# Completion signalling of the per-buffer edge-list gathers in the fused adjacency build of a three-layer GNN kernel

A Trainium2 kernel in raw Bass, reviewed for correctness before it was run.

## The reference

~~~python
import numpy as np
import jax
import jax.numpy as jnp
def _softmax(x, axis=-1):
    return jax.nn.softmax(x, axis=axis)
def _gelu(x):
    return jax.nn.gelu(x, approximate=True)
def _silu(x):
    return jax.nn.silu(x)
def _sigmoid(x):
    return jax.nn.sigmoid(x)
def _layernorm(x, axis=-1, eps=1e-05):
    m = jnp.mean(x, axis=axis, keepdims=True)
    v = jnp.var(x, axis=axis, keepdims=True)
    return (x - m) / jnp.sqrt(v + eps)
def _scatter_add(tgt, idx, src, axis=0):
    return tgt.at[idx].add(src)
def _segment_sum(src, seg, n):
    return jax.ops.segment_sum(src, seg, n)
kernel_name = 'mk_gnn_resnorm_d2_gnn_r16_fe7fdb'
def setup_inputs(seed: int=0):
    np.random.seed(seed)
    _w = jnp.asarray
    def _rec_inputs():
        import jax
        import jax.numpy as jnp
        _gk = jax.random.key(seed)
        x = -0.0003713 + 1 * jax.random.normal(jax.random.fold_in(_gk, 1), (6250, 128), jnp.float32)
        src = jax.random.randint(jax.random.fold_in(_gk, 2), (200000,), 0, 6250, jnp.int32)
        dst = jax.random.randint(jax.random.fold_in(_gk, 3), (200000,), 0, 6250, jnp.int32)
        _o = jnp.argsort(dst, stable=True)
        src = src[_o]
        dst = dst[_o]
        edge_weight = jax.random.uniform(jax.random.fold_in(_gk, 12), (200000,), jnp.float32, 0.0, 0.999999)
        return (x, src, dst, edge_weight)
    x, src, dst, edge_weight = _rec_inputs()
    def _L0_gnn_setup():
        import jax, jax.numpy as jnp
        import numpy as np
        N = 6250
        E = 100000
        H = 128
        L = 3
        def _gru_cell(m, h, w_ih, w_hh, b_ih, b_hh):
            gi = m @ w_ih.T + b_ih
            gh = h @ w_hh.T + b_hh
            i_r, i_z, i_n = jnp.split(gi, 3, axis=-1)
            h_r, h_z, h_n = jnp.split(gh, 3, axis=-1)
            r = jax.nn.sigmoid(i_r + h_r)
            zg = jax.nn.sigmoid(i_z + h_z)
            n = jnp.tanh(i_n + r * h_n)
            return (1.0 - zg) * n + zg * h
        key = jax.random.key(seed)
        ks = jax.random.split(key, 8)
        z = jax.random.normal(ks[0], (N, H), dtype=jnp.float32)
        edge_index = jax.random.randint(ks[1], (2, E), 0, N, dtype=jnp.int64)
        edge_weight = jax.random.uniform(ks[2], (E,), dtype=jnp.float32)
        s = 1.0 / np.sqrt(H)
        weight = jax.random.uniform(ks[3], (L, H, H), minval=-s, maxval=s, dtype=jnp.float32)
        w_ih = jax.random.uniform(ks[4], (3 * H, H), minval=-s, maxval=s, dtype=jnp.float32)
        w_hh = jax.random.uniform(ks[5], (3 * H, H), minval=-s, maxval=s, dtype=jnp.float32)
        b_ih = jax.random.uniform(ks[6], (3 * H,), minval=-s, maxval=s, dtype=jnp.float32)
        b_hh = jax.random.uniform(ks[7], (3 * H,), minval=-s, maxval=s, dtype=jnp.float32)
        return {'z': z, 'edge_weight': edge_weight, 'weight': weight, 'w_ih': w_ih, 'w_hh': w_hh, 'b_ih': b_ih, 'b_hh': b_hh, 'edge_index': edge_index}
    _L0_gnn_all = _L0_gnn_setup()
    _L0_gnn_in = {k: v for k, v in _L0_gnn_all.items() if k in ('weight', 'w_ih', 'w_hh', 'b_ih', 'b_hh')}
    del _L0_gnn_all
    def _L1_gnn_setup():
        import jax, jax.numpy as jnp
        import numpy as np
        N_NODES = 6250
        N_EDGES = 100000
        D = 128
        NUM_LAYERS = 3
        def _gin_layer(x, src, dst, W, b):
            agg = jax.ops.segment_sum(x[src], dst, num_segments=N_NODES)
            h = (x + agg) @ W.T + b
            return jax.nn.relu(h)
        key = jax.random.key(seed)
        ks = jax.random.split(key, 2 + 2 * NUM_LAYERS)
        x = jax.random.normal(ks[0], (N_NODES, D), dtype=jnp.float32)
        edge_index = jax.random.randint(ks[1], (2, N_EDGES), 0, N_NODES, dtype=jnp.int64)
        scale = 1.0 / np.sqrt(D)
        inp = {'x': x, 'edge_index': edge_index}
        for i in range(NUM_LAYERS):
            inp[f'W{i}'] = jax.random.uniform(ks[2 + 2 * i], (D, D), dtype=jnp.float32, minval=-scale, maxval=scale)
            inp[f'b{i}'] = jax.random.uniform(ks[3 + 2 * i], (D,), dtype=jnp.float32, minval=-scale, maxval=scale)
        return inp
    _L1_gnn_all = _L1_gnn_setup()
    _L1_gnn_in = {k: v for k, v in _L1_gnn_all.items() if k in ('W0', 'b0', 'W1', 'b1', 'W2', 'b2')}
    del _L1_gnn_all
    return {'x': x, 'src': src, 'dst': dst, 'edge_weight': edge_weight, 'L0_gnn_weight': _L0_gnn_in['weight'], 'L0_gnn_w_ih': _L0_gnn_in['w_ih'], 'L0_gnn_w_hh': _L0_gnn_in['w_hh'], 'L0_gnn_b_ih': _L0_gnn_in['b_ih'], 'L0_gnn_b_hh': _L0_gnn_in['b_hh'], 'L1_gnn_W0': _L1_gnn_in['W0'], 'L1_gnn_b0': _L1_gnn_in['b0'], 'L1_gnn_W1': _L1_gnn_in['W1'], 'L1_gnn_b1': _L1_gnn_in['b1'], 'L1_gnn_W2': _L1_gnn_in['W2'], 'L1_gnn_b2': _L1_gnn_in['b2']}
def reference(x, src, dst, edge_weight, L0_gnn_weight, L0_gnn_w_ih, L0_gnn_w_hh, L0_gnn_b_ih, L0_gnn_b_hh, L1_gnn_W0, L1_gnn_b0, L1_gnn_W1, L1_gnn_b1, L1_gnn_W2, L1_gnn_b2):
    import jax
    import jax.numpy as jnp
    def _L0_gnn_ref(z, edge_weight, weight, w_ih, w_hh, b_ih, b_hh, edge_index):
        import jax, jax.numpy as jnp
        import numpy as np
        N = 6250
        E = 100000
        H = 128
        L = 3
        def _gru_cell(m, h, w_ih, w_hh, b_ih, b_hh):
            gi = m @ w_ih.T + b_ih
            gh = h @ w_hh.T + b_hh
            i_r, i_z, i_n = jnp.split(gi, 3, axis=-1)
            h_r, h_z, h_n = jnp.split(gh, 3, axis=-1)
            r = jax.nn.sigmoid(i_r + h_r)
            zg = jax.nn.sigmoid(i_z + h_z)
            n = jnp.tanh(i_n + r * h_n)
            return (1.0 - zg) * n + zg * h
        src = edge_index[0]
        dst = edge_index[1]
        x = z
        for l in range(L):
            m = x @ weight[l]
            msg = m[src] * edge_weight[:, None]
            agg = jax.ops.segment_sum(msg, dst, num_segments=N)
            x = _gru_cell(agg, x, w_ih, w_hh, b_ih, b_hh)
        return x
    def _L1_gnn_ref(x, edge_index, W0, b0, W1, b1, W2, b2):
        import jax, jax.numpy as jnp
        import numpy as np
        N_NODES = 6250
        N_EDGES = 100000
        D = 128
        NUM_LAYERS = 3
        def _gin_layer(x, src, dst, W, b):
            agg = jax.ops.segment_sum(x[src], dst, num_segments=N_NODES)
            h = (x + agg) @ W.T + b
            return jax.nn.relu(h)
        src, dst = (edge_index[0], edge_index[1])
        for W, b in ((W0, b0), (W1, b1), (W2, b2)):
            x = _gin_layer(x, src, dst, W, b)
        return x
    edge_index = jnp.stack([src, dst])
    x = _layernorm(x + _L0_gnn_ref(x, edge_weight, L0_gnn_weight, L0_gnn_w_ih, L0_gnn_w_hh, L0_gnn_b_ih, L0_gnn_b_hh, edge_index), axis=-1)
    x = _layernorm(x + _L1_gnn_ref(x, edge_index, L1_gnn_W0, L1_gnn_b0, L1_gnn_W1, L1_gnn_b1, L1_gnn_W2, L1_gnn_b2), axis=-1)
    return x
_drawn_inputs = setup_inputs
def setup_inputs(seed=0):
    import zlib
    import numpy as np
    out = dict(_drawn_inputs(seed))
    spreads = {}
    factors = {'L1_gnn_b0': 3.709, 'L1_gnn_b1': 34.591, 'L1_gnn_b2': 200.0}
    for name, (base, spread) in spreads.items():
        noise = np.random.default_rng([zlib.crc32(name.encode()), seed]).standard_normal(out[name].shape)
        drawn = base * np.exp(spread * noise) if base else spread * noise
        out[name] = jnp.asarray(drawn.astype(out[name].dtype))
    for name, factor in factors.items():
        out[name] = (out[name] * factor).astype(out[name].dtype)
    return out
~~~

## The kernel before

This version failed with a semaphore race:

~~~text
SemaphoreRace: DVE (I-10745) waits for semaphore $162 s_near >= 16, which can be met by Pool (I-775) (incremented it to 16) and also by Pool (I-789) (incremented it to 32): on hardware the wait may pass after either.
~~~

Parts that the change does not touch are left out, as marked.

~~~python
from contextlib import ExitStack
import concourse.bass as bass
from concourse import mybir
F32 = mybir.dt.float32
I32 = mybir.dt.int32
I16 = mybir.dt.int16
F16 = mybir.dt.float16
BF16 = mybir.dt.bfloat16
ALU = mybir.AluOpType
ACT = mybir.ActivationFunctionType
P = 128
N_NODES = 6250
N_EDGES = 200000
N_LAYERS = 3
EPS = 1e-5
NORM_BOUND = 12.0
TINY = 2.0 ** -100
EXPONENT = 0x7F800000
MAGNITUDE = 0x7FFFFFFF
ONE_EXP = 1 << 23
BIAS = 127
HALF_TOP = 14
TILES = -(-N_NODES // P)
NODES = TILES * P
FULL = N_NODES // P
TAIL = N_NODES - FULL * P
GROUPS = 14
GW = NODES // GROUPS
SUB = GW // 4
PARTS = GW // SUB
STRIPS = NODES // SUB
WIDE = TILES + 1
ROW = TILES * SUB
SIZE = STRIPS * P * ROW
SLAB_TILES = [(0, 13), (13, 25), (25, 37), (37, 49)]
SLABS = len(SLAB_TILES)
SH = 13
HALF_TILES = [(0, 25), (25, 49)]
HALVES = len(HALF_TILES)
HH = 25
WIN = 2
SLOTS = P
SHARE = SLOTS // WIN
OWN = SHARE - 1
LANES = 112
GATHERS = NODES // WIN // LANES
WINDOWS = GATHERS * LANES
FOREIGN = P
LEAP = 336
REACH = 416
LEAPS = -(-N_EDGES // LEAP)
LAST_LEAP = (N_EDGES - REACH) // LEAP
assert LAST_LEAP * LEAP + REACH == N_EDGES and REACH >= LEAP + SHARE
AHEAD_SPANS = 4
BATCH = 8
BUFS = 2
UNIT = 4
UNITS = BATCH // UNIT
WPARTS = 3
KINDS = 1 + WPARTS
SPAN = WIN * LANES
STRIP_BATCHES = SUB // WIN // BATCH
STRIPS_PER_GATHER = SPAN // SUB
BATCHES = STRIPS_PER_GATHER * STRIP_BATCHES
GATES_AT = 1
FIRST_BATCH = 1
PAIRS = GROUPS // 2
PT = TILES // PAIRS
PAIR_CHUNKS = [(0, 4), (4, PT)]
OUT_CHUNKS = [(0, 3), (3, PT)]
Y_BANKS = [0, 1, 6, 7] * 3 + [2, 3]
EB = 125
BLOCKS = N_EDGES // EB
CHUNK = 4
CHUNKS = [(c, min(CHUNK, TILES - c)) for c in range(0, TILES, CHUNK)]
NC = len(CHUNKS)
def gnn_program(nc, x, src, dst, firsts, nodes, edges, edge_weight, gnn_w, w_ih, w_hh, b_ih, b_hh,
                W0, b0, W1, b1, W2, b2, out):
    ctx = ExitStack()
    with ctx:
        def sb(name, shape, dt=F32):
            return ctx.enter_context(nc.sbuf_tensor(name, shape, dt))
        def sem(name):
            return ctx.enter_context(nc.semaphore(name))
        adj_w = nc.dram_tensor("adj_w", [SIZE + P], F32).ap()
        adj_c = nc.dram_tensor("adj_c", [SIZE + P], F32).ap()
        adj_h = nc.dram_tensor("adj_h", [SIZE], F16).ap()
        x_keep = nc.dram_tensor("x_keep", [P, NODES], F32).ap()
# ... lines 89 to 97 left out
        Y = sb("Y", [P, TILES, P])
# ... lines 99 to 167 left out
        src_r, dst_r = fallback(0, I32), fallback(1, I32)
        w_r, same, both, junk = (fallback(i) for i in range(2, 6))
        tjunk = fallback(6, F32, STRIPS - 1)
        ps = ctx.enter_context(nc.psum_tensor("ps", [P, 8, 512], F32))
        s_bases = sem("s_bases")
        s_const = sem("s_const")
        s_in = sem("s_in")
        s_zfill = sem("s_zfill")
        s_zero = sem("s_zero")
        s_ld = [sem(f"s_ld{i}") for i in range(5)]
        s_bv = sem("s_bv")
        s_scw = sem("s_scw")
        s_scc = sem("s_scc")
        s_scattered = sem("s_scattered")
        s_slab = [sem(f"s_slab{s}") for s in range(SLABS)]
        s_used = sem("s_used")
        s_setp = sem("s_setp")
        s_warm = sem("s_warm")
        s_pad = sem("s_pad")
        s_xt = sem("s_xt")
        s_wt = sem("s_wt")
        s_brz = sem("s_brz")
        s_yp0 = sem("s_yp0")
        s_ye0 = sem("s_ye0")
        s_yp1 = sem("s_yp1")
        s_ye1 = sem("s_ye1")
        s_keep = sem("s_keep")
        s_kept = sem("s_kept")
        s_yp = sem("s_yp")
        s_ye = sem("s_ye")
        s_agg = sem("s_agg")
        s_evac = sem("s_evac")
        s_gate = sem("s_gate")
        s_rz = sem("s_rz")
        s_gv = sem("s_gv")
        s_n = sem("s_n")
        s_cur = sem("s_cur")
        s_sum = sem("s_sum")
        s_mean = sem("s_mean")
        s_cent = sem("s_cent")
        s_sq = sem("s_sq")
        s_var = sem("s_var")
        s_std = sem("s_std")
        s_rec = sem("s_rec")
        s_spread = sem("s_spread")
        s_norm = sem("s_norm")
        s_res = sem("s_res")
        s_outp = sem("s_outp")
        s_outa = sem("s_outa")
        s_sc = sem("s_sc")
        s_bnd = sem("s_bnd")
        s_yh = sem("s_yh")
        s_mark = sem("s_mark")
        s_tops = sem("s_tops")
        s_out = sem("s_out")
        s_first = sem("s_first")
        s_pv = sem("s_pv")
        s_leap = sem("s_leap")
        s_index = sem("s_index")
        s_near = sem("s_near")
        s_steps = sem("s_steps")
        s_take = sem("s_take")
        s_wsrc = sem("s_wsrc")
        s_own = sem("s_own")
        s_key = sem("s_key")
        s_cov = sem("s_cov")
        s_found = sem("s_found")
        s_flag = sem("s_flag")
        s_sum0 = sem("s_sum0")
        s_flip0 = sem("s_flip0")
        s_stat0 = sem("s_stat0")
        s_std0 = sem("s_std0")
        s_norm0 = sem("s_norm0")
        s_flip1 = sem("s_flip1")
        s_add1 = sem("s_add1")
        s_stat1 = sem("s_stat1")
        s_std1 = sem("s_std1")
        s_norm1 = sem("s_norm1")
        s_colp = sem("s_colp")
        s_cola = sem("s_cola")
        s_colv = sem("s_colv")
        s_hot = sem("s_hot")
        s_zero_hot = sem("s_zero_hot")
        s_bmm = sem("s_bmm")
        s_bev = sem("s_bev")
        s_sw = [sem(f"s_sw{i}") for i in range(2 * STRIPS_PER_GATHER)]
        s_sh = [sem(f"s_sh{b}") for b in range(STRIPS_PER_GATHER)]
        s_fagg = sem("s_fagg")
        s_fev = sem("s_fev")
        s_fgate = sem("s_fgate")
        s_frz = sem("s_frz")
        s_fgv = sem("s_fgv")
        s_fn = sem("s_fn")
        s_slab_h = [sem(f"s_slab_h{i}") for i in range(2 * HALVES)]
        s_used_h = sem("s_used_h")
        s_act = sem("s_act")
        s_mark_dve = sem("s_mark_dve")
        s_mark_pool = sem("s_mark_pool")
        s_mark_pe = sem("s_mark_pe")
        GV = 5
        EV = 2
        BV = 23
        N_IN = 17
        N_CONST = 16
        AHEAD = 2
        KEY_STEPS = 6
        INDEX_STEPS = 3
        OWN_TILES = 4
        COL_STEPS = 2 * WPARTS
        HOT = 2 + WPARTS
        KEYS_AT, STEPS_AT, LEAPS_AT = 2, 4, 10
        TRANSPOSE_AT = 8
        FETCH_AT = 6, 9
        NEAR_AT = 12
        OWN_STEPS = 3
        RZ_AT, MIX_AT, TANH_AT, BLEND_AT = 2, 5, 5, 8
        START = 1
        FREE = 2
        SC = 9
        SC_FIRST = SC + 2
        STAT = 2 * PT + 2
        STAT1_AT = [0, 8, 18]
        STAT1 = 18
        LAST_ACT = 5
# ... lines 292 to 302 left out
        ROWS = 3
# ... lines 304 to 333 left out
        AGG_BANK, COLUMN_BANK, RZ_BANK, IH_BANK = 4, 5, 6, 7
# ... lines 335 to 458 left out
                    sp.wait_ge(s_outa, j + 1)
                    if c < FULL:
                        sp.dma_start(out[c * P:(c + n) * P, :].rearrange("(t p) f -> p t f", p=P), out_buf[:, c:c + n, :])\
                          .then_inc(s_out, 16)
                    else:
                        sp.dma_start(out[FULL * P:N_NODES, :], out_buf[0:TAIL, FULL, :]).then_inc(s_out, 16)
                sp.wait_ge(s_out, 16 * NC)
        @block.gpsimd
        def _(pool):
            pool.iota(bases[:, :, :], pattern=[[1, WIN], [SPAN, GATHERS + AHEAD_SPANS]], base=0, channel_multiplier=WIN,
                      allow_small_or_imprecise_dtypes=True).then_inc(s_bases, 1)
            pool.memset(ident[:, :], 0.0).then_inc(s_const, 1)
            pool.memset(earlier[:, :], 1.0).then_inc(s_const, 1)
            pool.wait_ge(s_const, 2)
            pool.affine_select(out=ident[:, :], in_=ident[:, :], compare_op=ALU.not_equal, fill=1.0,
                               base=0, pattern=[[-1, P]], channel_multiplier=1).then_inc(s_const, 1)
            pool.affine_select(out=earlier[:, :], in_=earlier[:, :], compare_op=ALU.is_gt, fill=0.0,
                               base=0, pattern=[[-1, EB]], channel_multiplier=1).then_inc(s_const, 1)
            pool.iota(thresholds[:, :], pattern=[[SUB, STRIPS - 1]], base=SUB, channel_multiplier=0,
                      allow_small_or_imprecise_dtypes=True).then_inc(s_const, 1)
            pool.iota(row_id[:, :], pattern=[[0, 1]], base=0, channel_multiplier=1,
                      allow_small_or_imprecise_dtypes=True).then_inc(s_const, 1)
            pool.memset(eps_t[:, :], EPS).then_inc(s_const, 1)
            pool.memset(averager[:, :], 1.0 / P).then_inc(s_const, 1)
            pool.memset(row_averager[:, 0:GROUPS - 1], 0.0).then_inc(s_const, 1)
            pool.memset(row_averager[:, GROUPS - 1:GROUPS], 1.0 / P).then_inc(s_const, 1)
            pool.memset(row_averager[:, GROUPS:GROUPS - 1 + P], 0.0).then_inc(s_const, 1)
            pool.memset(x_tops[:, :], NORM_BOUND).then_inc(s_const, 1)
            pool.iota(iota_lo[:, :], pattern=[[1, P]], base=0, channel_multiplier=0,
                      allow_small_or_imprecise_dtypes=True).then_inc(s_const, 1)
            pool.iota(iota_key[:, :], pattern=[[1, WIDE]], base=-FOREIGN, channel_multiplier=0,
                      allow_small_or_imprecise_dtypes=True).then_inc(s_const, 1)
            pool.memset(ones[:, :], 1.0).then_inc(s_const, 1)
            pool.iota(own_i[:, :, :], pattern=[[1, WIN], [WIN * LANES, GATHERS]], base=0, channel_multiplier=WIN)\
                .then_inc(s_const, 1)
            pool.memset(own_key[:, :, GATHERS:GATHERS + 1], 0.0).then_inc(s_const, 1)
            pool.memset(own_lo[:, :, GATHERS:GATHERS + 1], 0.0).then_inc(s_const, 1)
            def add_own(t, par):
                pool.tensor_copy(stage(weights_now), weights_of(par)).then_inc(s_own, 1)
                for to, own in ((key_now, own_key), (lo_now, own_lo)):
                    slots = stage(to).rearrange("p (d e) -> p d e", e=SHARE)[:, :, OWN:SHARE]
                    pool.tensor_copy(slots, own[:, :, bass.ds(t, 1)]).then_inc(s_own, 1)
            def near_rows(g, buf):
                made = [0]
                def index_step(ins):
                    made[0] += 1
                    ins.then_inc(s_index, 1)
                    pool.wait_ge(s_index, INDEX_STEPS * g + made[0])
                    pool.sem_inc(s_mark_pool, 1)
                pool.wait_ge(s_leap, g + 1)
                pool.sem_inc(s_mark_pool, 1)
                index_step(pool.tensor_scalar(leap_f[:, :], n_leaps[:, :], -1.0, float(LAST_LEAP), ALU.add, ALU.min))
                index_step(pool.tensor_scalar(leap_i[:, buf:buf + 1], leap_f[:, :], 0.0, 1.0, ALU.max, ALU.mult))
                index_step(pool.tensor_scalar(leap_start[:, buf:buf + 1], leap_f[:, :], 0.0, float(LEAP), ALU.max, ALU.mult))
                assert made[0] == INDEX_STEPS
            def gather_near(buf):
                pool.indirect_dma_start(out=near[:, buf, :], out_offset=None,
                                        in_=nodes[0:(LAST_LEAP + 1) * LEAP].rearrange("(b e) -> b e", e=LEAP),
                                        in_offset=bass.IndirectOffsetOnAxis(ap=leap_i[:, buf:buf + 1], axis=0))\
                    .then_inc(s_near, 16)
            def take_places(g, buf):
                pool.wait_ge(s_steps, WIN * (g + 1))
                pool.sem_inc(s_mark_pool, 1)
                pool.tensor_scalar(take_now[:, :], steps_in[:, :], leap_start[:, buf:buf + 1], float(N_EDGES - OWN),
                                   ALU.add, ALU.min).then_inc(s_take, 1)
                pool.wait_ge(s_take, g + 1)
                pool.sem_inc(s_mark_pool, 1)
            def gather(par, d):
                pool.indirect_dma_start(out=edges_now[:, par, d * SHARE:d * SHARE + OWN, :].bitcast(I32)
                                        .rearrange("p e k -> p (e k)"), out_offset=None, in_=edges,
                                        in_offset=bass.IndirectOffsetOnAxis(ap=take_now[:, d:d + 1], axis=0))\
                    .then_inc(s_wsrc, 16)
            def make_columns(t, par):
                made = [0]
                def col_step(ins):
                    made[0] += 1
                    ins.then_inc(s_colv, 1)
                    pool.wait_ge(s_colv, COL_STEPS * t + made[0])
                    pool.sem_inc(s_mark_pool, 1)
                pool.wait_ge(s_cola, t + 1)
                pool.sem_inc(s_mark_pool, 1)
                def twice(v):
                    return v.rearrange("p k (w o) -> p k w o", o=1)
                rest = transposed[:, 2:3, :]
                col_step(pool.tensor_copy(columns[:, par, 0:2, :, :],
                                          twice(transposed[:, 0:2, :]).to_broadcast([P, 2, LANES, 2])))
                for p in range(WPARTS):
                    part = columns[:, par, 2 + p:3 + p, :, :]
                    col_step(pool.tensor_copy(part, twice(rest).to_broadcast([P, 1, LANES, 2])))
                    if p < WPARTS - 1:
                        col_step(pool.tensor_tensor(twice(rest), twice(rest), part[:, :, :, 0:1], ALU.subtract))
                assert made[0] == COL_STEPS
            for par in range(2):
                pool.memset(edges_now[:, par, :, :], 0.0).then_inc(s_zero_hot, 1)
            pool.wait_ge(s_zero_hot, 2)
            for g in range(2):
                near_rows(g, g)
                gather_near(g)
            take_places(0, 0)
            for d in range(WIN):
                gather(0, d)
            near_rows(2, 0)
            gather_near(0)
            pool.wait_ge(s_key, OWN_TILES + KEY_STEPS)
            pool.sem_inc(s_mark_pool, 1)
            add_own(0, 0)
            take_places(1, 1)
            gather(1, 0)
            make_columns(0, 0)
            gather(1, 1)
            with pool.Fori(0, GATHERS // 2) as i:
                for par in range(2):
                    t = 2 * i + par
                    pool.wait_ge(s_key, OWN_TILES + KEY_STEPS * (t + 2))
                    pool.wait_ge(s_colp, t + 1)
                    pool.sem_inc(s_mark_pool, 1)
                    add_own(t + 1, 1 - par)
                    take_places(t + 2, par)
                    for d, k in enumerate(FETCH_AT):
# ... lines 578 to 602 left out
        def _(pe):
# ... lines 604 to 796 left out
            def slots_to_partitions(t):
# ... lines 798 to 801 left out
                mm.then_inc(s_colp, 1)
            def build_unit(n, buf, a):
                pe.wait_ge(s_bev, EV * (UNITS * n + a + 1))
                for w in range(a * UNIT, (a + 1) * UNIT):
                    for part in range(WPARTS):
                        for d in range(WIN):
                            slots = slice(d * SHARE, (d + 1) * SHARE)
                            sums = psum_unit(a)[:, d, :, w % UNIT, :]
                            if part == 0:
                                rhs = hot[slots, buf, w, 0:2, 0:TILES]
                            else:
                                rhs = hot[slots, buf, w, 1 + part, 0:TILES]
                                sums = sums[:, 1, :]
                            mm = pe.matmul(sums, hot_lo[slots, buf, w, :], rhs,
                                           start=(part == 0), stop=(part == WPARTS - 1))
                mm.then_inc(s_bmm, 1)
# ... lines 818 to 824 left out
            def fused_gates(n):
# ... lines 826 to 834 left out
                pe.matmul(ps[:, IH_BANK, SPAN:2 * SPAN], wT[:, 5, :], xg, start=True, stop=True).then_inc(s_fgate, 1)
            def build_span(t, slot, n_gates):
                pe.wait_ge(s_cola, t + 1)
                for k in range(BATCHES):
                    n = BATCHES * t + k
                    if k == TRANSPOSE_AT:
                        slots_to_partitions(t + 1)
                    if k == GATES_AT and n_gates is not None:
                        fused_gates(n_gates)
                    pe.wait_ge(s_hot, HOT * (n + 1))
                    for a in range(UNITS):
# ... lines 846 to 927 left out
        def _(act):
# ... lines 929 to 1065 left out
            def fused_tanh(n):
                act.wait_ge(s_fgv, START + GV * n + 2)
                act.activation(n_t[:, 0:SPAN], t_t[:, 0:SPAN], ACT.Tanh).then_inc(s_fn, 1)
            def evac_span(t, par, use, n_gates):
                for k in range(BATCHES):
                    if isinstance(t, int) and t == 0 and k < NC:
                        c, n = CHUNKS[k]
                        act.wait_ge(s_yp0, k + 1)
                        act.activation(Y[:, c:c + n, :], ps[:, 6 + k % 2, 0:n * P].rearrange("p (c f) -> p c f", f=P), ACT.Copy)\
                           .then_inc(s_ye0, 1)
                    if n_gates is not None and k == 0:
                        fused_evac(n_gates)
                    if k == TRANSPOSE_AT:
                        act.wait_ge(s_colv, COL_STEPS * (t + 1))
                        take_columns(t + 1)
                    if n_gates is not None and k == RZ_AT:
                        fused_sigmoids(n_gates)
                    if n_gates is not None and k == TANH_AT:
                        fused_tanh(n_gates)
                    n = BATCHES * t + k
                    b, part = divmod(k, STRIP_BATCHES)
                    if part == 0:
                        act.wait_ge(s_sh[b], 16 * (t + 1))
                        act.wait_ge(s_sw[STRIPS_PER_GATHER * par + b], 16 * (use + 1))
                    for a in range(UNITS):
                        act.wait_ge(s_bmm, UNITS * (BUFS + n) + a + 1)
# ... lines 1092 to 1143 left out
        def _(dve):
# ... lines 1145 to 1260 left out
                first_lows(4, 8)
                statistics(PAIRS - 1, (4, 5))
                first_lows(8, 2 * PAIRS)
            def finish(p, c):
                k0, k1 = OUT_CHUNKS[c]
                n, t0, done = k1 - k0, PT * p + k0, STAT1 * p + STAT1_AT[c]
                dve.wait_ge(s_flip1, 2 * p + c + 1)
                if c == 0:
                    dve.wait_ge(s_norm1, START + PT * p)
                dve.tensor_tensor(res_tile(t0, n), res_tile(t0, n), ps[:, 4 + c, 0:n * P], ALU.add).then_inc(s_add1, 1)
                dve.wait_ge(s_add1, 2 * p + c + 1)
                dve.sem_inc(s_mark_dve, 1)
                for k in range(k0, k1):
                    dve.bn_stats(halves[:, k, :], res_tile(PT * p + k)).then_inc(s_stat1, 1)
                dve.wait_ge(s_stat1, done + n)
                dve.sem_inc(s_mark_dve, 1)
                for k in range(k0, k1):
                    dve.bn_aggr(moments[:, k, :], halves[:, k, :]).then_inc(s_stat1, 1)
                dve.wait_ge(s_std1, 2 * p + c + 1)
                dve.reciprocal(scales[:, k0:k1], deviations[:, k0:k1]).then_inc(s_stat1, 1)
                dve.wait_ge(s_stat1, done + 2 * n + 1)
                dve.scalar_tensor_tensor(out=shifts[:, k0:k1], in0=moments[:, k0:k1, 0:1].rearrange("p k o -> p (k o)"),
                                         scalar=-1.0, in1=scales[:, k0:k1], op0=ALU.mult, op1=ALU.mult).then_inc(s_stat1, 1)
            def count_layers():
                for l in range(N_LAYERS):
                    if l:
                        dve.wait_ge(s_act, FREE + l * GROUPS)
                        dve.wait_ge(s_tops, l * GROUPS)
                        find_scale(l, 2)
                        scale_weights(l)
                        take_weights(l, 8, 3)
                        for j, (c, n) in enumerate(CHUNKS):
                            dve.wait_ge(s_yh, y_base(l, TILES) + j + 1)
                            dve.tensor_tensor(Y_low[:, c:c + n, :],
                                              ps[:, 4 + j % 4, 0:n * P].rearrange("p (t f) -> p t f", f=P),
                                              Y_high[:, c:c + n, :], ALU.subtract).then_inc(s_ye1, 1)
                    if l < N_LAYERS - 1:
                        with dve.Fori(0, GROUPS) as g:
                            dve.wait_ge(s_act, FREE + l * GROUPS + g + 1)
                            dve.sem_inc(s_mark, 1)
                            dve.tensor_reduce(x_tops[:, bass.ds(g, 1)], group(xT, g), mybir.AxisListType.X, ALU.max)\
                               .then_inc(s_tops, 1)
                with dve.Fori(0, PAIRS - 1) as p:
                    for c in range(2):
                        finish(p, c)
                for c in range(2):
                    finish(PAIRS - 1, c)
                dve.wait_ge(s_stat1, STAT1 * PAIRS)
                for k in range(LAST_ACT, PT):
                    t = PT * (PAIRS - 1) + k
                    dve.tensor_scalar(res_tile(t), res_tile(t), scales[:, k:k + 1], shifts[:, k:k + 1], ALU.mult, ALU.add)\
                       .then_inc(s_norm1, 1)
            def by_share(v):
                return v.rearrange("p (d e) -> p d e", e=SHARE)
            def count_leaps(g):
                if not isinstance(g, int) or g:
                    dve.wait_ge(s_index, INDEX_STEPS * g)
                dve.tensor_scalar(counted[:, :], firsts_s[:, :], bases[:, 0, bass.ds(g, 1)], 0.0, ALU.is_lt, ALU.add,
                                  accum_out=n_leaps[:, :]).then_inc(s_leap, 1)
            def count_steps(g, buf):
                dve.wait_ge(s_near, 16 * (g + 1))
                if not isinstance(g, int) or g:
                    dve.wait_ge(s_take, g)
                for d in range(WIN):
                    dve.tensor_scalar(counted[:, 0:REACH], near[:, buf, :], bases[:, d, bass.ds(g, 1)], 0.0, ALU.is_lt,
                                      ALU.add, accum_out=steps_in[:, d:d + 1]).then_inc(s_steps, 1)
            def make_keys(t, par):
                made = [OWN_TILES]
                def key_step(ins):
                    made[0] += 1
                    ins.then_inc(s_key, 1)
                    dve.wait_ge(s_key, KEY_STEPS * t + made[0])
                def gathered(v):
                    return by_share(v)[:, :, 0:OWN]
                dve.wait_ge(s_wsrc, 16 * WIN * (t + 1))
                for d in range(WIN):
                    key_step(dve.tensor_scalar(by_share(stage(hits))[:, d, 0:OWN], nodes_of(par, d), bases[:, d, bass.ds(t, 1)],
                                               0.0, ALU.is_equal, ALU.add, accum_out=found[:, d, bass.ds(t, 1)]))
                key_step(dve.tensor_scalar(stage(int_now, I32), sources_of(par), 7, None, ALU.logical_shift_right))
                key_step(dve.scalar_tensor_tensor(out=gathered(stage(key_now)), in0=gathered(stage(hits)),
                                                  scalar=float(-FOREIGN), in1=gathered(stage(int_now, I32)),
                                                  op0=ALU.mult, op1=ALU.add))
                key_step(dve.tensor_scalar(stage(int_now, I32), sources_of(par), P - 1, None, ALU.bitwise_and))
                key_step(dve.tensor_copy(stage(lo_now), stage(int_now, I32)))
                assert made[0] == OWN_TILES + KEY_STEPS
            def fused_mix(n):
                r, t = r_t[:, 0:SPAN], t_t[:, 0:SPAN]
                dve.wait_ge(s_fgate, START + n + 1)
                dve.wait_ge(s_fn, START + n)
                dve.wait_ge(s_frz, START + 2 * n + 1)
                dve.scalar_tensor_tensor(out=t, in0=ps[:, IH_BANK, SPAN:2 * SPAN], scalar=bhh[:, 2:3], in1=r,
                                         op0=ALU.add, op1=ALU.mult).then_inc(s_fgv, 1)
                dve.wait_ge(s_fgv, START + GV * n + 1)
                dve.scalar_tensor_tensor(out=t, in0=ps[:, IH_BANK, 0:SPAN], scalar=bih[:, 2:3], in1=t,
                                         op0=ALU.add, op1=ALU.add).then_inc(s_fgv, 1)
            def fused_blend(n):
                xg = xT[:, bass.ds(n * SPAN, SPAN)]
                dve.wait_ge(s_fn, START + n + 1)
                dve.tensor_tensor(xg, xg, n_t[:, 0:SPAN], ALU.subtract).then_inc(s_fgv, 1)
                dve.wait_ge(s_fgv, START + GV * n + 3)
                dve.wait_ge(s_frz, START + 2 * n + 2)
                dve.tensor_tensor(xg, xg, z_t[:, 0:SPAN], ALU.mult).then_inc(s_fgv, 1)
                dve.wait_ge(s_fgv, START + GV * n + 4)
                dve.tensor_tensor(xg, xg, n_t[:, 0:SPAN], ALU.add).then_inc(s_fgv, 1)
            def hot_span(t, par, n_gates):
                dve.wait_ge(s_colv, COL_STEPS * (t + 1))
                for k in range(BATCHES):
                    if k == KEYS_AT:
                        dve.wait_ge(s_colp, t + 1)
                        make_keys(t + 1, 1 - par)
                    if k == STEPS_AT:
                        count_steps(t + 2, par)
                    if k == LEAPS_AT:
                        count_leaps(t + 3)
                    if n_gates is not None and k == MIX_AT:
                        fused_mix(n_gates)
                    if n_gates is not None and k == BLEND_AT:
                        fused_blend(n_gates)
                    n = BATCHES * t + k
                    buf = k % BUFS
                    dve.wait_ge(s_bmm, UNITS * (n + 1))
                    dve.tensor_tensor(in_pairs(hot[:, buf, :, 0, :]), every_window(iota_key, WIDE),
                                      values(par, 0, k, WIDE), ALU.is_equal).then_inc(s_hot, 1)
                    dve.tensor_tensor(in_pairs(hot_lo[:, buf, :, :]), every_window(iota_lo, P),
                                      values(par, 1, k, P), ALU.is_equal).then_inc(s_hot, 1)
                    dve.wait_ge(s_hot, HOT * n + 1)
                    for part in range(WPARTS):
                        dve.tensor_tensor(in_pairs(hot[:, buf, :, 1 + part, :]), in_pairs(hot[:, buf, :, 0, :]),
                                          values(par, 2 + part, k, WIDE), ALU.mult).then_inc(s_hot, 1)
            dve.wait_ge(s_bases, 1)
            dve.wait_ge(s_first, 16)
            count_leaps(0)
            dve.wait_ge(s_const, N_CONST)
            real = slice(0, GATHERS)
            dve.tensor_scalar(own_tile[:, :, :], own_i[:, :, :], 7, None, ALU.logical_shift_right).then_inc(s_key, 1)
            dve.tensor_scalar(own_row[:, :, :], own_i[:, :, :], P - 1, None, ALU.bitwise_and).then_inc(s_key, 1)
            dve.wait_ge(s_key, 2)
            dve.tensor_scalar(own_key[:, :, real], own_tile[:, :, :], float(-FOREIGN), None, ALU.add).then_inc(s_key, 1)
            dve.tensor_copy(own_lo[:, :, real], own_row[:, :, :]).then_inc(s_key, 1)
            count_leaps(1)
            count_steps(0, 0)
            count_leaps(2)
            count_steps(1, 1)
            make_keys(0, 0)
            hot_span(0, 0, None)
            hot_span(1, 1, None)
            dve.wait_ge(s_setp, NC + 1)
            dve.tensor_tensor(brz[:, :], bih[:, 0:2], bhh[:, 0:2], ALU.add).then_inc(s_brz, 1)
            dve.wait_ge(s_keep, 16)
            with dve.Fori(0, GATHERS // 2 - 1) as i:
                for par in range(2):
                    hot_span(2 * i + 2 + par, par, 2 * i + par)
            dve.wait_ge(s_key, OWN_TILES + KEY_STEPS * (GATHERS + 1))
            dve.tensor_reduce(covered[:, :], found[:, :, real],
                              mybir.AxisListType.XY, ALU.add).then_inc(s_found, 1)
            dve.wait_ge(s_cov, 1)
            dve.tensor_scalar(flag[:, :], ps[0:1, COLUMN_BANK, 0:1], float(N_EDGES), None, ALU.is_equal).then_inc(s_flag, 1)
            for n in (GATHERS - 2, GATHERS - 1):
                fused_mix(n)
                fused_blend(n)
            dve.wait_ge(s_fgv, START + GV * GATHERS)
            dve.wait_ge(s_flag, 1)
            fits = dve.value_load(flag[0:1, 0:1], min_val=0, max_val=1)
            with dve.If(fits):
                gru_layers(1, 1)
                last_gru_layer()
                count_layers()
            with dve.Else():
                for sent in s_sw:
                    dve.wait_ge(sent, 16 * (1 + GATHERS // 2))
                for sent in s_sh:
                    dve.wait_ge(sent, 16 * (1 + GATHERS))
                dve.memset(ring_flat[:, 0:ROW], 0.0).then_inc(s_zfill, 1)
                with dve.Fori(0, BLOCKS) as b:
                    for s in s_ld:
                        dve.wait_ge(s, 16 * (b + 1))
                    dve.wait_ge(s_scattered, START + b)
                    done = [0]
                    def step(ins):
                        done[0] += 1
                        ins.then_inc(s_bv, 1)
                        if done[0] < BV:
                            dve.wait_ge(s_bv, START + BV * b + done[0])
                    strip, major, minor, col, rep, keep, m1, m2 = (scal[:, i:i + 1] for i in range(8))
                    step(dve.tensor_scalar(same, src_r[:, :], src_c[:, 0:1], None, ALU.is_equal))
                    step(dve.scalar_tensor_tensor(out=both, in0=dst_r[:, :], scalar=dst_c[:, 0:1], in1=same,
                                                  op0=ALU.is_equal, op1=ALU.mult))
                    for other, acc in ((w_r, w_sum), (both, count), (earlier, n_before)):
                        step(dve.tensor_tensor_reduce(junk, both, other[:, :], 1.0, 0.0, ALU.mult, ALU.add,
                                                      acc[:, :]))
                    step(dve.tensor_scalar(lo_i[:, :], src_c[:, :], P - 1, None, ALU.bitwise_and))
                    step(dve.tensor_scalar(hi_i[:, :], src_c[:, :], 7, None, ALU.logical_shift_right))
                    step(dve.tensor_scalar(eighth_i[:, :], dst_c[:, :], WIN * UNIT - 1, None, ALU.bitwise_and))
                    step(dve.tensor_scalar(odd_i[:, :], dst_c[:, :], WIN - 1, None, ALU.bitwise_and))
                    step(dve.tensor_scalar(m1, dst_c[:, :], 1.0, None, ALU.mult))
                    step(dve.tensor_scalar(tjunk, thresholds[:, :], m1, 0.0, ALU.is_le, ALU.add,
                                           accum_out=strip))
                    step(dve.scalar_tensor_tensor(out=major, in0=strip, scalar=float(P), in1=lo_i[:, :],
                                                  op0=ALU.mult, op1=ALU.add))
                    step(dve.scalar_tensor_tensor(out=col, in0=strip, scalar=float(-SUB), in1=dst_c[:, :],
                                                  op0=ALU.mult, op1=ALU.add))
                    step(dve.scalar_tensor_tensor(out=col, in0=eighth_i[:, :], scalar=-0.5, in1=col,
                                                  op0=ALU.mult, op1=ALU.add))
                    step(dve.scalar_tensor_tensor(out=col, in0=odd_i[:, :], scalar=UNIT - 0.5, in1=col,
                                                  op0=ALU.mult, op1=ALU.add))
                    step(dve.scalar_tensor_tensor(out=minor, in0=hi_i[:, :], scalar=float(SUB), in1=col,
                                                  op0=ALU.mult, op1=ALU.add))
                    step(dve.tensor_scalar(rep, n_before[:, :], 0.0, None, ALU.is_gt))
                    step(dve.tensor_scalar(keep, n_before[:, :], 0.0, None, ALU.is_equal))
                    step(dve.tensor_scalar(m1, major, float(ROW), keep, ALU.mult, ALU.mult))
                    step(dve.scalar_tensor_tensor(out=part_i[:, 0:1], in0=rep, scalar=float(SIZE), in1=m1,
# ... lines 1472 to 1489 left out
_INS = ['x', 'src', 'dst', 'firsts', 'nodes', 'edges', 'edge_weight', 'L0_gnn_weight', 'L0_gnn_w_ih', 'L0_gnn_w_hh', 'L0_gnn_b_ih', 'L0_gnn_b_hh',
        'L1_gnn_W0', 'L1_gnn_b0', 'L1_gnn_W1', 'L1_gnn_b1', 'L1_gnn_W2', 'L1_gnn_b2']
def kernel(**inputs):
# ... lines 1493 to 1502 left out
    for name in _INS:
        a = _np.ascontiguousarray(inputs[name])
        arrays[f"in_{name}"] = a
        args.append(nc.dram_tensor(f"in_{name}", a.shape, _mybir.dt.from_np(a.dtype), kind="ExternalInput").ap())
    args.append(nc.dram_tensor("out_0", (N_NODES, P), _mybir.dt.float32, kind="ExternalOutput").ap())
# ... lines 1508 to 1511 left out
~~~

## The change

The adjacency build looks up, for each span of nodes, a 416-entry window of the sorted destination list, gathered into one of two `near` buffers, and counts steps in it on the Vector engine. Two such gathers may be in flight at once, so each buffer now has its own completion semaphore. `count_steps` takes a use count and waits for that buffer's own number of gathers. `hot_span` passes the use count through both the straight-line prologue and the runtime loop.

~~~diff
--- before.py
+++ after.py
@@ -223,9 +223,9 @@
         s_first = sem("s_first")
         s_pv = sem("s_pv")
         s_leap = sem("s_leap")
         s_index = sem("s_index")
-        s_near = sem("s_near")
+        s_near = [sem(f"s_near{b}") for b in range(2)]
         s_steps = sem("s_steps")
         s_take = sem("s_take")
         s_wsrc = sem("s_wsrc")
         s_own = sem("s_own")
@@ -514,9 +514,9 @@
             def gather_near(buf):
                 pool.indirect_dma_start(out=near[:, buf, :], out_offset=None,
                                         in_=nodes[0:(LAST_LEAP + 1) * LEAP].rearrange("(b e) -> b e", e=LEAP),
                                         in_offset=bass.IndirectOffsetOnAxis(ap=leap_i[:, buf:buf + 1], axis=0))\
-                    .then_inc(s_near, 16)
+                    .then_inc(s_near[buf], 16)
             def take_places(g, buf):
                 pool.wait_ge(s_steps, WIN * (g + 1))
                 pool.sem_inc(s_mark_pool, 1)
                 pool.tensor_scalar(take_now[:, :], steps_in[:, :], leap_start[:, buf:buf + 1], float(N_EDGES - OWN),
@@ -1316,10 +1316,10 @@
                 if not isinstance(g, int) or g:
                     dve.wait_ge(s_index, INDEX_STEPS * g)
                 dve.tensor_scalar(counted[:, :], firsts_s[:, :], bases[:, 0, bass.ds(g, 1)], 0.0, ALU.is_lt, ALU.add,
                                   accum_out=n_leaps[:, :]).then_inc(s_leap, 1)
-            def count_steps(g, buf):
-                dve.wait_ge(s_near, 16 * (g + 1))
+            def count_steps(g, buf, use):
+                dve.wait_ge(s_near[buf], 16 * (use + 1))
                 if not isinstance(g, int) or g:
                     dve.wait_ge(s_take, g)
                 for d in range(WIN):
                     dve.tensor_scalar(counted[:, 0:REACH], near[:, buf, :], bases[:, d, bass.ds(g, 1)], 0.0, ALU.is_lt,
@@ -1361,16 +1361,16 @@
                 dve.wait_ge(s_frz, START + 2 * n + 2)
                 dve.tensor_tensor(xg, xg, z_t[:, 0:SPAN], ALU.mult).then_inc(s_fgv, 1)
                 dve.wait_ge(s_fgv, START + GV * n + 4)
                 dve.tensor_tensor(xg, xg, n_t[:, 0:SPAN], ALU.add).then_inc(s_fgv, 1)
-            def hot_span(t, par, n_gates):
+            def hot_span(t, par, use, n_gates):
                 dve.wait_ge(s_colv, COL_STEPS * (t + 1))
                 for k in range(BATCHES):
                     if k == KEYS_AT:
                         dve.wait_ge(s_colp, t + 1)
                         make_keys(t + 1, 1 - par)
                     if k == STEPS_AT:
-                        count_steps(t + 2, par)
+                        count_steps(t + 2, par, use + 1)
                     if k == LEAPS_AT:
                         count_leaps(t + 3)
                     if n_gates is not None and k == MIX_AT:
                         fused_mix(n_gates)
@@ -1397,20 +1397,20 @@
             dve.wait_ge(s_key, 2)
             dve.tensor_scalar(own_key[:, :, real], own_tile[:, :, :], float(-FOREIGN), None, ALU.add).then_inc(s_key, 1)
             dve.tensor_copy(own_lo[:, :, real], own_row[:, :, :]).then_inc(s_key, 1)
             count_leaps(1)
-            count_steps(0, 0)
+            count_steps(0, 0, 0)
             count_leaps(2)
-            count_steps(1, 1)
+            count_steps(1, 1, 0)
             make_keys(0, 0)
-            hot_span(0, 0, None)
-            hot_span(1, 1, None)
+            hot_span(0, 0, 0, None)
+            hot_span(1, 1, 0, None)
             dve.wait_ge(s_setp, NC + 1)
             dve.tensor_tensor(brz[:, :], bih[:, 0:2], bhh[:, 0:2], ALU.add).then_inc(s_brz, 1)
             dve.wait_ge(s_keep, 16)
             with dve.Fori(0, GATHERS // 2 - 1) as i:
                 for par in range(2):
-                    hot_span(2 * i + 2 + par, par, 2 * i + par)
+                    hot_span(2 * i + 2 + par, par, i + 1, 2 * i + par)
             dve.wait_ge(s_key, OWN_TILES + KEY_STEPS * (GATHERS + 1))
             dve.tensor_reduce(covered[:, :], found[:, :, real],
                               mybir.AxisListType.XY, ALU.add).then_inc(s_found, 1)
             dve.wait_ge(s_cov, 1)
~~~

## The check

The check is the build for the chip, then a run in the instruction-level simulator with its race detector on. The run must end, and the outputs must be finite and agree with the reference within bounds. The ways it can end:

A. it passes
B. a data race: two accesses to the same memory (SBUF, PSUM or DRAM) that nothing orders, a PSUM bank conflict among them
C. a semaphore race: a wait that different increments can meet, or an increment or clear that is not ordered with a wait and can change what the wait sees
D. deadlock or hang: instructions wait on each other for ever, whether the build finds the cycle, the simulator stops, or the run times out
E. NaN or inf turns up in an output or on the way
F. wrong values: finite, but they differ from the reference by more than the check allows
G. a read of memory that was never written or still holds another tile's data, or an access out of bounds
H. the build refuses the kernel: no space, an operand or instruction that the hardware rules do not allow, or a check of the builder such as low-precision accumulation
I. the chip stops the program with an error

## The review, before the run

The change replaces one DMA semaphore by two, indexed by buffer. The Trainium skill's DMA page describes the old fault: two DMAs in flight on one semaphore can fill each other's count, so each in-flight slot needs its own.

**Counts.** `gather_near` runs for g = 0, 1, 2 before the Pool loop (buffers 0, 1, 0).
- `count_steps(0, 0, 0)` waits for `s_near[0]` at 16, met by g=0. `count_steps(1, 1, 0)` waits for `s_near[1]` at 16, met by g=1.
- `hot_span(0, 0, 0, None)` calls `count_steps(2, 0, 1)`, which waits for 32 on buffer 0, met by g=2. `hot_span(1, 1, 0, None)` counts g=3 at 32 on buffer 1.
- In the loop t = 2i+2+par and use = i+1. So g = 2(i+2)+par, and the wait is 16(i+3), the (i+3)th gather on that buffer. The last counted span is g=29, at 240 on buffer 1.

All calls of `hot_span` and `count_steps` shown carry the new argument.

**Can a later gather meet an earlier wait?** The second gather on buffer 0 follows `take_places(0, 0)`, whose `pool.wait_ge(s_steps, WIN * (g + 1))` needs both DVE counts of g=0. Those come after DVE's wait for 16. For g=3, `take_places(1, 1)` gives the same order through `s_steps` at 4. In the loop `take_places(t + 2, par)` precedes the next near gather if `NEAR_AT` follows `FETCH_AT` as named. Each semaphore then has one DMA outstanding. The same chain protects `near[:, buf, :]` and the DMA's index column `leap_i[:, buf]` from being overwritten early.

**Neighbouring semaphores.**
- `s_leap` / `s_index`: `count_leaps(g)` waits for 3g, and Pool reaches 3g only after its own `s_leap` wait. They alternate strictly.
- `s_steps` / `s_take`: `count_steps(g)` waits for `s_take` at g before rewriting `steps_in`. This is safe.
- `s_wsrc`: two gathers share it, but the wait is for 16·WIN·(t+1), the sum of both. The next pair is issued after Pool's wait on `s_key`.
- `s_key`, `s_colp`, `s_cola`, `s_colv`: the next increment always follows the reader's wait, through `add_own` and the transposition.

**Deadlock.** DVE runs leaps 0, leaps 1, steps 0, leaps 2, steps 1, keys 0. Pool's near rows 0 and 1, `take_places(0, 0)`, gathers and near rows 2 need exactly those in turn. Within a span, `count_leaps(t + 3)` at k=10 feeds near rows t+3. No cycle found. The last leap count is g=30, and `bases` has 32 columns.

**Arithmetic.** LAST_LEAP is 594, and 594·336+416 = 200000. Where the clamp to LAST_LEAP does not cut the start back, the first edge for d=0 lies at most 336 past the start, and d=1 adds one degree, within 416; where it does, the window reaches the last edge. All values are integers below 2^24. The index view covers 199920 elements, so the last row reads 80 past the view but inside 200000 entries, assuming `nodes` holds one per edge. That is a small bounds doubt.

**Same-engine writes.** Both `tensor_scalar` calls in `count_steps` write `counted[:, 0:REACH]` with nothing between them. Nobody reads `counted`, and one engine writes it in order, so this should not count as a race.

**Resources.** The listing now makes 110 semaphores. `s_near` was numbered 162 as the 63rd, so the last lands near 209, below 256. The wait expression is still linear in the loop register.

**Least trust.** The Pool loop's tail is not shown. If it gathers once per trip, it makes 31 gathers and DVE waits for 30, so the last transfer into `near[:, 0, :]` is not waited for in the code shown. That is harmless unless `near` shares space with a later buffer. A hidden use of `s_near` as a single semaphore would fail at build. The earlier failure also stopped the run at the first near wait, so everything after it rests on reading alone.

Chances: A 64%, B 8%, C 9%, D 4%, E 1%, F 6%, G 3%, H 4%, I 1%.

Forecast: A

## The result

The version failed with a data race.

~~~text
RaceCondition: Single-core race (core 0)
WRITE(late) without proper synchronization with prior op WRITE(late) which is DVE instruction #7, but this WRITE is only synchronized with DVE instructions through #4.
Prior Instruction I-10743 : DVE TensorScalarPtr wait:S[s_index]>=3 out=[dt.bfloat16@late_set:[[768, 112], [1, 596]], dt.float32@n_leaps_set:[[1, 112], [1, 1]]] in=[dt.int16@firsts_s_set:[[596, 112], [1, 596]], dt.float32@bases_set+1:[[64, 112], [1, 1]], 0] op0=AluOpType.is_lt reverse0=False op1=AluOpType.add reverse1=False apply_transpose=False is_tensor_scalar_addr=False is_scalar_tensor_tensor=False is_tensor_tensor_scan=False negate_second_output=False  update:S[s_leap]++1
Current Instruction I-10745 : DVE TensorScalarPtr wait:S[s_near0]>=16 out=[dt.bfloat16@late_set:[[768, 112], [1, 416]], dt.float32@steps_in_set:[[2, 112], [1, 1]]] in=[dt.int16@shared_set+10976:[[17920, 112], [1, 416]], dt.float32@bases_set:[[64, 112], [1, 1]], 0] op0=AluOpType.is_lt reverse0=False op1=AluOpType.add reverse1=False apply_transpose=False is_tensor_scalar_addr=False is_scalar_tensor_tensor=False is_tensor_tensor_scan=False negate_second_output=False  update:S[s_steps]++1
~~~

## The repair

A later version passed the same check. Against the failing version:

~~~diff
--- before.py
+++ after.py
@@ -388,18 +388,20 @@
                           .then_inc(s_sw[STRIPS_PER_GATHER * par + b], 16)
             for s in s_sw:
                 sp.wait_ge(s, 16 * (1 + GATHERS // 2))
             for s in s_sh:
                 sp.wait_ge(s, 16 * (1 + GATHERS))
             sp.wait_ge(s_bmm, UNITS * (BUFS + BATCHES * GATHERS))
             sp.wait_ge(s_hot, HOT * BATCHES * GATHERS)
             sp.wait_ge(s_colp, GATHERS + 1)
             sp.wait_ge(s_wsrc, 16 * WIN * (GATHERS + 2))
+            for buf in range(2):
+                sp.wait_ge(s_near[buf], 16 * ((GATHERS + 4 - buf) // 2))
             sp.wait_ge(s_colv, COL_STEPS * (GATHERS + 1))
             sp.wait_ge(s_keep, 16)
             sp.wait_ge(s_fagg, GATHERS)
             sp.wait_ge(s_flag, 1)
             fits = sp.value_load(flag[0:1, 0:1], min_val=0, max_val=1)
             with sp.If(fits):
                 layer_streams(adj_w, 0, 1)
                 sp.dma_start(resT, x_keep).then_inc(s_kept, 16)
                 layer_streams(adj_w, 1, N_LAYERS - 2)
@@ -502,24 +504,24 @@
                 made = [0]
                 def index_step(ins):
                     made[0] += 1
                     ins.then_inc(s_index, 1)
                     pool.wait_ge(s_index, INDEX_STEPS * g + made[0])
                     pool.sem_inc(s_mark_pool, 1)
                 pool.wait_ge(s_leap, g + 1)
                 pool.sem_inc(s_mark_pool, 1)
                 index_step(pool.tensor_scalar(leap_f[:, :], n_leaps[:, :], -1.0, float(LAST_LEAP), ALU.add, ALU.min))
-                index_step(pool.tensor_scalar(leap_i[:, buf:buf + 1], leap_f[:, :], 0.0, 1.0, ALU.max, ALU.mult))
+                index_step(pool.tensor_scalar(leap_i[:, buf:buf + 1], leap_f[:, :], 0.0, float(LEAP), ALU.max, ALU.mult))
                 index_step(pool.tensor_scalar(leap_start[:, buf:buf + 1], leap_f[:, :], 0.0, float(LEAP), ALU.max, ALU.mult))
                 assert made[0] == INDEX_STEPS
             def gather_near(buf):
                 pool.indirect_dma_start(out=near[:, buf, :], out_offset=None,
-                                        in_=nodes[0:(LAST_LEAP + 1) * LEAP].rearrange("(b e) -> b e", e=LEAP),
+                                        in_=nodes.rearrange("(e o) -> e o", o=1),
                                         in_offset=bass.IndirectOffsetOnAxis(ap=leap_i[:, buf:buf + 1], axis=0))\
                     .then_inc(s_near[buf], 16)
             def take_places(g, buf):
                 pool.wait_ge(s_steps, WIN * (g + 1))
                 pool.sem_inc(s_mark_pool, 1)
                 pool.tensor_scalar(take_now[:, :], steps_in[:, :], leap_start[:, buf:buf + 1], float(N_EDGES - OWN),
                                    ALU.add, ALU.min).then_inc(s_take, 1)
                 pool.wait_ge(s_take, g + 1)
                 pool.sem_inc(s_mark_pool, 1)
@@ -1309,25 +1311,31 @@
                 for k in range(LAST_ACT, PT):
                     t = PT * (PAIRS - 1) + k
                     dve.tensor_scalar(res_tile(t), res_tile(t), scales[:, k:k + 1], shifts[:, k:k + 1], ALU.mult, ALU.add)\
                        .then_inc(s_norm1, 1)
             def by_share(v):
                 return v.rearrange("p (d e) -> p d e", e=SHARE)
             def count_leaps(g):
                 if not isinstance(g, int) or g:
                     dve.wait_ge(s_index, INDEX_STEPS * g)
+                    dve.wait_ge(s_leap, g)
+                if not isinstance(g, int) or g > 2:
+                    dve.wait_ge(s_steps, WIN * g)
                 dve.tensor_scalar(counted[:, :], firsts_s[:, :], bases[:, 0, bass.ds(g, 1)], 0.0, ALU.is_lt, ALU.add,
                                   accum_out=n_leaps[:, :]).then_inc(s_leap, 1)
             def count_steps(g, buf, use):
                 dve.wait_ge(s_near[buf], 16 * (use + 1))
                 if not isinstance(g, int) or g:
                     dve.wait_ge(s_take, g)
+                dve.wait_ge(s_leap, max(g, 2) + 1 if isinstance(g, int) else g + 1)
                 for d in range(WIN):
+                    if not isinstance(g, int) or g or d:
+                        dve.wait_ge(s_steps, WIN * g + d)
                     dve.tensor_scalar(counted[:, 0:REACH], near[:, buf, :], bases[:, d, bass.ds(g, 1)], 0.0, ALU.is_lt,
                                       ALU.add, accum_out=steps_in[:, d:d + 1]).then_inc(s_steps, 1)
             def make_keys(t, par):
                 made = [OWN_TILES]
                 def key_step(ins):
                     made[0] += 1
                     ins.then_inc(s_key, 1)
                     dve.wait_ge(s_key, KEY_STEPS * t + made[0])
                 def gathered(v):
@@ -1392,20 +1400,20 @@
             count_leaps(0)
             dve.wait_ge(s_const, N_CONST)
             real = slice(0, GATHERS)
             dve.tensor_scalar(own_tile[:, :, :], own_i[:, :, :], 7, None, ALU.logical_shift_right).then_inc(s_key, 1)
             dve.tensor_scalar(own_row[:, :, :], own_i[:, :, :], P - 1, None, ALU.bitwise_and).then_inc(s_key, 1)
             dve.wait_ge(s_key, 2)
             dve.tensor_scalar(own_key[:, :, real], own_tile[:, :, :], float(-FOREIGN), None, ALU.add).then_inc(s_key, 1)
             dve.tensor_copy(own_lo[:, :, real], own_row[:, :, :]).then_inc(s_key, 1)
             count_leaps(1)
+            count_leaps(2)
             count_steps(0, 0, 0)
-            count_leaps(2)
             count_steps(1, 1, 0)
             make_keys(0, 0)
             hot_span(0, 0, 0, None)
             hot_span(1, 1, 0, None)
             dve.wait_ge(s_setp, NC + 1)
             dve.tensor_tensor(brz[:, :], bih[:, 0:2], bhh[:, 0:2], ALU.add).then_inc(s_brz, 1)
             dve.wait_ge(s_keep, 16)
             with dve.Fori(0, GATHERS // 2 - 1) as i:
                 for par in range(2):
~~~

## Which parts matter

Each of these was run through the same check:

- the repair without its part at lines 511 to 511 (from `index_step(pool.tensor_scalar(leap_i[:, buf:buf + 1], leap_f[:, :], 0.`) of the failing version: passed the check
- the repair without its part at lines 1318 to 1318 (from `dve.tensor_scalar(counted[:, :], firsts_s[:, :], bases[:, 0, bass.ds(g`) of the failing version: passed the check
- only the part of the repair at lines 1324 to 1325 (from `for d in range(WIN):`) of the failing version: deadlocked ("DeadlockException: Deadlock detected! / simulate(): machine quiescent with 55 timeline(s) still parked — deadlock: /   core 0 I-10746: parked on SemWait { wait: SyncWait { sync_type: semaphore, id: 160, ant_name: Some("s_leap"), wait_mode: sem_ge_imm, wait_value: Some(3), wait_reg: None }, receive_overhead_ns: 7 }")
- the repair without its part at lines 397 to 397 (from `sp.wait_ge(s_colv, COL_STEPS * (GATHERS + 1))`) of the failing version: failed with a data race ("RaceCondition: Single-core race (core 0) / WRITE(shared) without proper synchronization with prior op WRITE(shared) that updates s_near0 to 256, but this WRITE only waited on s_near0 >= 240. Both are SDMA packets (numbered per (queue, engine) ring, over the whole run, in the order their producers registered them): prior is packets on SWDGE queue 0 (qPoolDynamic) engines 0,1,2,3,4,5,6,7,8,9,10,11,12,13,14,15 (#90 on engine 0); current is packets on HWDGE queue of SP (qSPDynamicHW) engines 0,1,2,3,4,5,6,7,8,9,10,11,12,13,14,15 (#178 on engine 0): different")
- the repair without its part at lines 1401 to 1402 (from `count_steps(0, 0, 0)`) of the failing version: deadlocked ("DeadlockException: Deadlock detected! / simulate(): machine quiescent with 54 timeline(s) still parked — deadlock: /   core 0 I-10749: parked on SemWait { wait: SyncWait { sync_type: semaphore, id: 160, ant_name: Some("s_leap"), wait_mode: sem_ge_imm, wait_value: Some(3), wait_reg: None }, receive_overhead_ns: 7 }")
- only the part of the repair at lines 397 to 397 (from `sp.wait_ge(s_colv, COL_STEPS * (GATHERS + 1))`) of the failing version: failed with a data race, as before

## Why

**The fault.** `count_leaps` and `count_steps` share one scratch output, `counted`, and in the prologue DVE writes it in `count_steps` with no wait that covers the previous write. The detector asks for such a wait or an explicit drain even between two instructions of the Vector engine.

DVE runs, in code order:
- `count_leaps(0)`
- `own_tile`, `own_row`, then `dve.wait_ge(s_key, 2)`
- `own_key`, `own_lo`
- `count_leaps(1)`
- `count_steps(0, 0, 0)`

The message matches the last two. The prior write waits on `S[s_index]>=3` and reads `bases_set+1`, so it is g=1 in `count_leaps`. The current one waits on `S[s_near0]>=16` and reads `bases_set` at offset 0, so it is g=0, d=0 in `count_steps`. Both write `late_set`, 596 and 416 elements wide.

**What DVE knows at that point.** `s_near0` reaches 16 from Pool's first gather. That gather follows `pool.wait_ge(s_leap, g + 1)` with g=0, so of DVE's work it proves only that DVE had finished through `count_leaps(0)`. The strongest proof DVE holds is its own `s_key >= 2`, which covers `own_row`. `count_leaps(1)` is the third DVE instruction after `own_row`, which fits "#7" against "through #4". The new semaphore therefore carries no proof about `count_leaps(1)`.

These lines are the same in the version before. That version stopped at the same I-10745 on the semaphore race, which hid this one. The split of `s_near` removed the first fault and did not create the second.

**What removes it.** Two parts work together.
- In `count_steps`, the repair adds a wait on `s_leap`, which for g=0 is `max(0, 2) + 1` = 3. It also adds `dve.wait_ge(s_steps, WIN * g + d)`, which orders d=0 before d=1.
- `count_leaps(2)` moves ahead of `count_steps(0, 0, 0)`.

Without the move, the waiter in code order is `count_steps(0, 0, 0)`. The increment it needs comes from `count_leaps(2)`, the next call behind it on the same engine, while `s_leap` stands at 2. Both runs that kept the wait without the move deadlocked on `s_leap` at 3. With the move, `count_leaps(2)` also no longer follows a `count_steps` that its `s_index` wait does not cover. This is a cure: the waits are on completion increments of the earlier writers.

**A second, separate fault.** The SP waits on `s_near[buf]` are needed as well. Pool gathers for g=0 to 30, which puts 16 gathers on buffer 0, or 256. DVE's last wait on that buffer is for g=28, at 240. The run without the SP waits failed with exactly those two numbers: a later SP DMA writes `shared`, and its waits do not cover the last gather. Adding only these waits still failed with a data race.

**What is not needed for this verdict.**
- The two waits added in `count_leaps` (line 1318) can go and the check still passes. The likely reason is that `hot_span` waits on `s_hot`, raised by later DVE instructions. In the prologue `s_index` supplies the order.
- The `LEAP` factor on `leap_i` can go too. That run does not show which branch of `dve.If(fits)` was taken. A wrong gather start could send the kernel to the fallback and still pass.

**Not settled.** The changed `nodes` view was not run alone. The `s_leap` and `s_steps` waits in `count_steps` were not run apart. Neither the move alone nor the repair without those waits was run; that the move needs them is from reading, since `s_near[0]` at 16 does not cover `count_leaps(2)`. That d=0 against d=1 would have been the next report is not run.

## On a chip

Probably no harm from the reported pair: in the code shown nothing reads `counted`, and the useful results go to `n_leaps` and `steps_in`, so on this evidence only the checker objects. The Trainium skill's "VectorE: DVE Perf Modes" says the drain between Vector instructions does not make a same-engine read after a write safe, but it reports nothing about two writes. The unwaited last gather is different: the skill's DMA page orders two DMAs only by a completion semaphore, so it could land on top of later data.

## The review in hindsight

The review looked at the right buffer and dismissed it: "Nobody reads `counted`, and one engine writes it in order, so this should not count as a race." It assumed that program order on one engine satisfies the detector. It also examined only the two writes inside `count_steps`, not the pair `count_leaps(1)` and `count_steps(0, 0, 0)`, although its deadlock section lists them in that order.

The kernel itself hinted at the rule. In the fallback, three `tensor_tensor_reduce` calls write the scratch `junk`, unread in the code shown, and `step` puts a wait on `s_bv` after each, as it does after the other steps shown. `count_steps` has no such wait. Asking what `s_near[0]` at 16 proves about DVE would have given `count_leaps(0)` and nothing later.

The note on the last transfer was right: 31 gathers, 30 waited for, harmful if `near` shares space. A run confirmed it with 256 against 240. It was left as a condition because the allocation lines are left out. The semaphore counts for the changed lines were also correct.

## What to carry to other kernels

Under this race detector, two writes by the Vector engine to the same scratch need a wait or an explicit drain that covers the first, even when nothing reads the scratch. For each wait, write down which of the engine's own earlier instructions it proves complete; beyond the transfer itself, a DMA semaphore proves about other engines no more than what its issuer had waited for. When adding a wait on an engine's own semaphore, check that the needed increment comes earlier in that engine's code, or the engine parks on itself. When a first failure is cured, recheck unchanged lines at the same instruction, since one report can hide another.
